# A change to a kernel

A Trainium2 kernel in raw Bass. Each change is traced through the code before it is run; then its result is given, and at the end why.

## The inputs

The reference program's inputs, by name, type and shape:

~~~text
L0_attn_x: float32 [8, 256, 128]
L0_attn_in_w: float32 [256, 128]
L0_attn_in_b: float32 [256]
L0_attn_conv_w: float32 [256, 1, 4]
L0_attn_conv_b: float32 [256]
L0_attn_xp_w: float32 [32, 256]
L0_attn_xp_b: float32 [32]
L0_attn_out_w: float32 [128, 16]
L0_attn_out_b: float32 [128]
L0_ffn_w1_w: float32 [512, 128]
L0_ffn_w1_s: float32 [512]
L0_ffn_w2_w: float32 [512, 128]
L0_ffn_w2_s: float32 [512]
L0_ffn_h1_w: float32 [512, 512]
L0_ffn_h1_s: float32 [512]
L0_ffn_h2_w: float32 [512, 512]
L0_ffn_h2_s: float32 [512]
L0_ffn_w3_w: float32 [128, 512]
L0_ffn_w3_s: float32 [128]
L1_attn_wq: float32 [128, 1024]
L1_attn_wk: float32 [128, 1024]
L1_attn_wv: float32 [128, 1024]
L1_attn_wo: float32 [1024, 128]
L1_attn_W1: float32 [16, 64, 64]
L1_attn_b1: float32 [16, 1, 64]
L1_attn_theta: float32 [16, 64, 1]
L1_attn_theta_bias: float32 [16, 1, 1]
L1_attn_alpha: float32 [64]
L1_attn_gamma: float32 [16, 1, 64]
L1_attn_beta: float32 [16, 1, 64]
L1_ffn_gate_w: float32 [8, 128]
L1_ffn_gate_b: float32 [8]
L1_ffn_w1: float32 [8, 128, 512]
L1_ffn_b1: float32 [8, 512]
L1_ffn_w2: float32 [8, 512, 128]
L1_ffn_b2: float32 [8, 128]
L1_ffn_sw1: float32 [128, 512]
L1_ffn_sb1: float32 [512]
L1_ffn_sw2: float32 [512, 128]
L1_ffn_sb2: float32 [128]
~~~

## The kernel

This version passes the check below. Parts that the changes do not touch are left out, as marked.

~~~python
from contextlib import ExitStack
import concourse.bass as bass
from concourse import mybir
F32 = mybir.dt.float32
I32 = mybir.dt.int32
U32 = mybir.dt.uint32
ALU = mybir.AluOpType
ACT = mybir.ActivationFunctionType
AX_X = mybir.AxisListType.X
P = 128
BATCH, SEQ, D = 8, 256, 128
TOK = BATCH * SEQ
NB = 512
NBLK = TOK // NB
BPB = NB // SEQ
HID = 512
KC = HID // P
DI, NST, TAPS = 256, 16, 4
DC = DI // P
PAD = TAPS - 1
NH, HD, CH = 16, 64, 64
NCH = SEQ // CH
NQ = NH // 2
QD = NQ * HD
EXP = 8
NE = EXP + 1
LN_EPS, TTT_EPS, TOPK_EPS = 1e-5, 1e-6, 1e-6
COLS = {}
_at = 0
for _name, _n in (("in_b", DC), ("conv_w", DC * TAPS), ("conv_b", DC), ("w1_s", KC), ("w2_s", KC),
# ... lines 31 to 35 left out
NCOLS = _at
M_CENTER, M_MEAN, M_NEG, M_VAR, M_IDENT = range(5)
class Signal:
    def __init__(self, sem, per):
        self.sem, self.per = sem, per
    def at(self, i, k):
        return i * self.per + (k + self.per)
    def before(self, i, k):
        return i * self.per + k
def build(nc, a, out):
    with ExitStack() as ctx:
        def sb(name, shape, dt=F32):
            return ctx.enter_context(nc.sbuf_tensor(name, shape, dt))
        def sem(name):
            return ctx.enter_context(nc.semaphore(name))
        credited = []
        def signal(name, per):
            s = Signal(sem(name), per)
            credited.append(s)
            return s
        x_sb = sb("x_sb", [P, TOK])
        xn = sb("xn", [P, TOK])
        mats = sb("mats", [P, 5 * P])
        cols = sb("cols", [P, NCOLS])
        eps_ln = sb("eps_ln", [P, 2])
        def mat(n):
            return mats[:, n * P:(n + 1) * P]
        def col(name, k=0, n=1, rows=P):
            return cols[0:rows, COLS[name][0] + k:COLS[name][0] + k + n]
        in_w = sb("in_w", [P, DI])
        l0 = sb("l0", [P, 2 * KC * HID + 2 * HID + KC * D])
        h1 = l0[:, 0:KC * HID].rearrange("p (k n) -> p k n", k=KC)
        h2 = l0[:, KC * HID:2 * KC * HID].rearrange("p (k n) -> p k n", k=KC)
        w1, w2 = (l0[:, 2 * KC * HID + n * HID:2 * KC * HID + (n + 1) * HID] for n in range(2))
        w3 = l0[:, 2 * KC * HID + 2 * HID:].rearrange("p (k n) -> p k n", k=KC)
        xp_w = sb("xp_w", [P, DC, 96])
        xp_row = sb("xp_row", [1, 96 + NB])
        out_w = sb("out_w", [NST, D])
        wq = sb("wq", [P, NH * HD])
        wk = sb("wk", [P, NH * HD])
        wt = sb("wt", [P, NH * HD])
        wo = sb("wo", [P, NQ, D])
        mw1 = sb("mw1", [P, NE, HID])
        mw2 = sb("mw2", [P, NE * KC, D])
        mb2 = sb("mb2", [EXP, D])
        gate_w = sb("gate_w", [P, EXP])
        wqo = sb("wqo", [P, D])
        w_th = sb("w_th", [P, NH])
        be_wo = sb("be_wo", [P, 1])
        w_init = sb("w_init", [P, QD])
        e_init = sb("e_init", [P, NH * HD])
        gg = sb("gg", [P, NH * HD])
        gb = sb("gb", [P, NH * HD])
        work = sb("work", [P, 12288])
        used = [0]
        def cut(n):
            used[0] += n
            assert used[0] <= 12288
            return work[:, used[0] - n:used[0]]
# ... lines 95 to 100 left out
        ssm = cut(5 * NB).rearrange("p (c n) -> p c n", c=5)
# ... lines 102 to 107 left out
        hid = cut(2 * KC * NB).rearrange("p (e f n) -> p e f n", e=2, f=KC)
        xb = sb("xb", [P, NB])
        combT = sb("combT", [EXP, NB])
        comb_bc = sb("comb_bc", [P, EXP, NB])
        xh, gx, eg, esum, ktok = (l0[:, n * NH * HD:(n + 1) * NH * HD] for n in range(5))
        wqT, wkT = comb_bc[:, 0:2], comb_bc[:, 2:4]
        sq2 = sb("sq2", [P, NH * HD])
        ttok = sb("ttok", [P, 2, NH * HD])
        sq = sb("sq", [P, NH * HD])
        wst = sb("wst", [P, BPB, QD])
        macc = sb("macc", [P, NB])
        mtmp = sb("mtmp", [P, NB])
        osb = l0[:, 5 * NH * HD:5 * NH * HD + NB]
        small = sb("small", [P, 400])
        pstat = small[:, 0:16]
        idx = sb("idx", [P, 4, 8], U32)
        ps = ctx.enter_context(nc.psum_tensor("ps", [P, 8 * NB], F32))
        def bank(n, rows=P, a0=0):
            return ps[a0:a0 + rows, n * NB:(n + 1) * NB]
        comb_dram = nc.dram_tensor("comb_dram", (EXP, NB), F32, kind="Internal").ap()
        ld_x, ld_small, ld_a, ld_b, ld_c = (sem(n) for n in ("ld_x", "ld_small", "ld_a", "ld_b", "ld_c"))
        ld_m = sem("ld_m")
        PREP = 12
        CLOADS = 12 * 16
        eps_set, pads_set = sem("eps_set"), sem("pads_set")
        stand, stand_dve = sem("stand"), sem("stand_dve")
        ln_centred, ln_sq, ln_var, ln_sd, ln_rs = (
            sem(n) for n in ("ln_centred", "ln_sq", "ln_var", "ln_sd", "ln_rs"))
        ln_out = signal("ln_out", 1)
# ... lines 137 to 151 left out
        a_o = signal("a_o", 1)
        a_w3 = signal("a_w3", 1)
        a_res = signal("a_res", 2)
        a_step = sem("a_step")
        p_dve, p_pe, p_pool = sem("p_dve"), sem("p_pe"), sem("p_pool")
        b_xb = signal("b_xb", 1)
        b_gate = signal("b_gate", 1)
        b_gz = signal("b_gz", 2)
        b_th = signal("b_th", 2)
        b_comb = signal("b_comb", 1)
        b_ct = signal("b_ct", 1)
        b_ctc = signal("b_ctc", 1)
        b_cst = signal("b_cst", 16)
        b_cbc = signal("b_cbc", 16)
        NRING = 2 * NQ + 6 * NCH + NE * KC
        r_pe = signal("r_pe", NRING)
        RA = 2 * NQ + 4 * NCH + NE * KC
# ... lines 169 to 190 left out
        m_mul = signal("m_mul", NE)
        m_add = signal("m_add", NE - 1)
        t_out = signal("t_out", 1)
        t_res = signal("t_res", 2)
        t_dma = signal("t_dma", 16)
        b_step = sem("b_step")
        BSTEPS = 12 + 17 * NCH
        RING0 = 4
        ring = [("k", q, r_act) for q in range(NQ)]
        def ring_pair(kind, c, who):
            return [(kind, (c, p), who) for p in range(2)]
        def ring_up(e):
            return [("up", (e, f), r_act) for f in range(KC)]
# ... lines 204 to 220 left out
        assert sum(r[2] is r_act for r in ring) == RA
        def ring_bank(kind, which):
            return RING0 + ring_no[(kind, which)] % 3
        def by_parity(t, p):
            return t[:, :].rearrange("p (q h d) -> p h q d", h=2, d=HD)[:, p]
        def by_batch(t):
            return t.rearrange("p (b c k) -> p b c k", b=BPB, c=NCH)
        def by_chunk(t):
            return t.rearrange("p (c b k) -> p b c k", b=BPB, c=NCH)
        def over_d(t):
            return t.unsqueeze(2).to_broadcast([P, NQ, HD])
        def qd(t):
            return t.rearrange("p (q d) -> p q d", q=NQ)
        def blk(i):
            return bass.ds(i * NB, NB)
        block = ctx.enter_context(nc.Block())
        @block.sync
        def _(sp):
            for s in credited:
                sp.sem_inc(s.sem, s.per)
            sp.dma_start(mats[:, :], a["mats"]).then_inc(ld_x, 16)
            sp.dma_start(x_sb[:, :], a["xT"]).then_inc(ld_x, 16)
            sp.dma_start(cols[:, :], a["cols"]).then_inc(ld_small, 16)
            sp.dma_start(in_w[:, :], a["in_w"]).then_inc(ld_a, 16)
            sp.dma_start(w1[:, :], a["w1"]).then_inc(ld_a, 16)
            sp.dma_start(w2[:, :], a["w2"]).then_inc(ld_a, 16)
            sp.dma_start(xp_w[:, :, :], a["xp_w"]).then_inc(ld_a, 16)
            sp.dma_start(xp_row[:, :], a["xp_row"]).then_inc(ld_a, 16)
            sp.dma_start(out_w[:, :], a["out_w"]).then_inc(ld_a, 16)
            sp.dma_start(h1[:, :, :], a["h1"]).then_inc(ld_b, 16)
            sp.dma_start(h2[:, :, :], a["h2"]).then_inc(ld_b, 16)
            sp.dma_start(w3[:, :, :], a["w3"]).then_inc(ld_b, 16)
            for dst, name in ((wq, "wq"), (wk, "wk"), (wt, "wv"), (mb2, "mb2"), (gate_w, "gate_w"),
                              (w_init, "w_init")):
                sp.dma_start(dst[:, :], a[name]).then_inc(ld_c, 16)
            sp.dma_start(e_init[:, :], a["e_init"]).then_inc(ld_c, 16)
            sp.dma_start(wo[:, :, :], a["wo"]).then_inc(ld_c, 16)
            sp.dma_start(gg[:, :], a["gamma_row"].partition_broadcast(P)).then_inc(ld_c, 16)
            sp.dma_start(gb[:, :], a["beta_row"].partition_broadcast(P)).then_inc(ld_c, 16)
            sp.dma_start(comb_bc[:, 0:2, :], a["wqT"]).then_inc(ld_c, 16)
            sp.dma_start(comb_bc[:, 2:4, :], a["wkT"]).then_inc(ld_c, 16)
            sp.dma_start(mw1[:, :, :], a["mw1"]).then_inc(ld_m, 16)
            sp.dma_start(mw2[:, :, :], a["mw2"]).then_inc(ld_m, 16)
            with sp.Fori(0, NBLK) as i:
                sp.wait_ge(b_ctc.sem, b_ctc.at(i, 1))
                sp.wait_ge(b_cbc.sem, b_cbc.before(i, 16))
                sp.dma_start(comb_dram, combT[:, :]).then_inc(b_cst.sem, 16)
                sp.wait_ge(b_cst.sem, b_cst.at(i, 16))
                sp.wait_ge(m_mul.sem, m_mul.before(i, NE))
                sp.dma_start(comb_bc[:, :, :], comb_dram.partition_broadcast(P)).then_inc(b_cbc.sem, 16)
                sp.wait_ge(t_res.sem, t_res.at(i, 2))
                sp.dma_start(out[:, bass.ds(i * NB, NB)], osb[:, :]).then_inc(t_dma.sem, 16)
            sp.wait_ge(t_dma.sem, t_dma.at(NBLK - 1, 16))
        @block.gpsimd
        def _(pool):
            pool.memset(eps_ln[:, 0:1], LN_EPS).then_inc(eps_set, 1)
            pool.memset(eps_ln[:, 1:2], TTT_EPS).then_inc(eps_set, 1)
            pool.memset(hpad[:, :, :, 0:PAD], 0.0).then_inc(pads_set, 1)
            pool.memset(small[:, 384:400], -0.5).then_inc(eps_set, 1)
            pool.wait_ge(eps_set, 3)
            pool.wait_ge(ld_c, CLOADS)
            pool.tensor_tensor(wt[:, :], wk[:, :], wt[:, :], ALU.subtract).then_inc(p_pool, 1)
            pool.tensor_tensor(gb[:, :], gg[:, :], gb[:, :], ALU.mult).then_inc(p_pool, 1)
            pool.wait_ge(p_pool, 2)
            pool.tensor_tensor(wt[:, :], wt[:, :], gg[:, :], ALU.mult).then_inc(p_pool, 1)
            pool.wait_ge(p_pool, 3)
            pool.tensor_tensor(gg[:, :], gg[:, :], gg[:, :], ALU.mult).then_inc(p_pool, 1)
            pool.wait_ge(p_pool, 4)
            with pool.Fori(0, NBLK) as i:
                def query_deviations(c):
                    pool.wait_ge(q_ve.sem, q_ve.at(i, c + 1))
                    pool.tensor_tensor(small[:, 240:256], small[:, 224:240], small[:, 384:400],
                                       ALU.pow).then_inc(q_r.sem, 1)
                for c in range(NCH):
                    pool.wait_ge(z_ve.sem, z_ve.at(i, c + 1))
                    pool.wait_ge(w_dve.sem, w_dve.before(i, 2 * c + 2) if c == 0 else w_dve.at(i, 2 * c))
                    pool.tensor_tensor(small[:, 16:32], small[:, 0:16], small[:, 384:400],
                                       ALU.pow).then_inc(z_r.sem, 1)
                    h = slice(0, QD)
                    pool.wait_ge(z_xh.sem, z_xh.at(i, 2 * c + 1))
                    pool.tensor_tensor(qd(gx[:, h]), qd(xh[:, h]), by_parity(gg, 0),
                                       ALU.mult).then_inc(z_gm.sem, 1)
                    pool.wait_ge(z_gm.sem, z_gm.at(i, c + 1))
                    pool.wait_ge(r_dve.sem, r_dve.at(i, taken_no[("t", (c, 0))]))
                    pool.tensor_tensor(gx[:, h], gx[:, h], ttok[:, c % 2, h], ALU.add).then_inc(z_gx.sem, 1)
                    if c:
                        query_deviations(c - 1)
                    pool.wait_ge(z_s2.sem, z_s2.at(i, c + 1))
                    pool.tensor_tensor(qd(sq[:, h]), qd(xh[:, h]), over_d(small[:, 48:56]),
                                       ALU.mult).then_inc(z_u.sem, 1)
                    if c:
                        pool.wait_ge(q_pe.sem, q_pe.at(i, 2 * c))
                    for p in range(2):
                        pool.wait_ge(z_eg.sem, z_eg.at(i, 2 * c + 1 + p))
                        pool.tensor_tensor(by_parity(esum, 1 - p), by_parity(e_init if c == 0 else esum, 1 - p),
                                           by_parity(eg, 1 - p), ALU.add).then_inc(z_es.sem, 1)
                query_deviations(NCH - 1)
        @block.tensor
        def _(pe):
            def layernorm(turn):
                base = turn * NBLK
                with pe.Fori(0, NBLK) as i:
                    pe.matmul(ps[:, bass.ds(i * 2 * NB, NB)], mat(M_CENTER), x_sb[:, blk(i)],
                              start=True, stop=True).then_inc(ln_centred, 1)
                with pe.Fori(0, NBLK) as i:
                    pe.wait_ge(ln_sq, i + base + 1)
                    pe.matmul(ps[:, bass.ds(i * 2 * NB + NB, NB)], mat(M_MEAN), lsq[:, bass.ds(i * 2 * NB, NB)],
                              start=True, stop=True).then_inc(ln_var, 1)
            pe.wait_ge(ld_x, 32)
            layernorm(0)
            pe.wait_ge(ln_out.sem, ln_out.at(NBLK - 1, 1))
            pe.wait_ge(ld_a, 6 * 16)
            with pe.Fori(0, NBLK) as i:
                for m in range(DC):
                    pe.wait_ge(a_g2.sem, a_g2.before(i, 2 + m + 1))
                    pe.matmul(bank(m), in_w[:, m * P:(m + 1) * P], xn[:, blk(i)],
                              start=True, stop=True).then_inc(a_in.sem, 1)
                for m in range(KC):
                    b = (2 + 2 * m) % 8
                    if m == 0:
                        pe.wait_ge(a_res.sem, a_res.before(i, 2))
                    if m == 1:
                        pe.wait_ge(a_g2.sem, a_g2.before(i, 2))
                    if m == 3:
                        pe.wait_ge(a_pad.sem, a_pad.at(i, DC))
                    pe.matmul(bank(b), w1[:, m * P:(m + 1) * P], xn[:, blk(i)], start=True, stop=True)
                    pe.matmul(bank(b + 1), w2[:, m * P:(m + 1) * P], xn[:, blk(i)],
                              start=True, stop=True).then_inc(a_w12.sem, 1)
                pe.wait_ge(ld_b, 3 * 16)
                pe.wait_ge(a_u.sem, a_u.at(i, 2))
                for k in range(KC):
                    pe.wait_ge(a_u.sem, a_u.at(i, k + 1))
                    for m in range(KC):
                        mm = pe.matmul(bank(2 + m), h1[:, k, m * P:(m + 1) * P], u0[:, k],
                                       start=(k == 0), stop=(k == KC - 1), skip_group_check=True)
                        if k == KC - 1:
                            mm.then_inc(a_h1.sem, 1)
                for k in range(KC):
                    pe.wait_ge(a_g1.sem, a_g1.at(i, k + 1))
                    for m in range(KC):
                        mm = pe.matmul(bank((6 + m) % 8), h2[:, k, m * P:(m + 1) * P], g1[:, k],
                                       start=(k == 0), stop=(k == KC - 1), skip_group_check=True)
                        if k == KC - 1:
                            mm.then_inc(a_h2.sem, 1)
                pe.wait_ge(a_hs.sem, a_hs.at(i, DC))
                for k in range(DC):
                    pe.matmul(bank(3, 96), xp_w[:, k], hs[:, k], start=(k == 0), stop=False)
                pe.matmul(bank(3, 96), xp_row[:, 0:96], xp_row[:, 96:96 + NB], start=False,
                          stop=True).then_inc(a_xp.sem, 1)
                for k in range(KC):
                    pe.wait_ge(a_g2.sem, a_g2.at(i, k + 1))
                    mm = pe.matmul(bank(2), w3[:, k], g2[:, k], start=(k == 0), stop=(k == KC - 1))
                mm.then_inc(a_w3.sem, 1)
                pe.wait_ge(a_y.sem, a_y.at(i, BPB))
                pe.matmul(bank(4), out_w[:, :], ssm[0:NST, 4], start=True, stop=True).then_inc(a_o.sem, 1)
            pe.wait_ge(ld_c, CLOADS)
            for q in range(NQ):
                pe.matmul(bank(6)[:, 0:P], wqT[:, q // 4, (q % 4) * P:(q % 4 + 1) * P], wo[:, q],
                          start=(q == 0), stop=(q == NQ - 1))
            for q in range(NQ):
                pe.matmul(bank(7)[:, 0:1], wo[:, q], col("beta", q), start=(q == 0), stop=(q == NQ - 1))
            for q in range(NQ):
                mm = pe.matmul(bank(7)[:, NH:2 * NH].rearrange("p (h q) -> p q h", h=2)[:, q],
                               wkT[:, q // 4, (q % 4) * P:(q % 4 + 1) * P], col("theta", 2 * q, 2),
                               start=True, stop=True)
            mm.then_inc(p_pe, 1)
            pe.wait_ge(a_res.sem, a_res.at(NBLK - 1, 2))
            pe.wait_ge(p_dve, 3)
            layernorm(1)
            pe.wait_ge(ln_out.sem, ln_out.at(2 * NBLK - 1, 1))
            pe.wait_ge(p_dve, PREP)
            pe.wait_ge(p_pool, 4)
            pe.wait_ge(ld_m, 2 * 16)
            with pe.Fori(0, NBLK) as i:
                def free(kind, which):
                    n = ring_no[(kind, which)] - 3
                    if n < 0:
                        n = max(m for m in range(-3, 0) if (m + NRING) % 3 == (n + 3) % 3)
                    k, w, s = ring[n]
                    pe.wait_ge(s.sem, (s.before if n < 0 else s.at)(i, taken_no[(k, w)]))
                    return bank(ring_bank(kind, which))
                def tokens(c):
                    return xb[:, c * P:(c + 1) * P]
                def project_targets(c):
                    for p in range(2):
                        pe.matmul(free("t", (c, p)), tokens(c), by_parity(wt, p), start=True,
                                  stop=True).then_inc(r_pe.sem, 1)
                def turn(kind, c, pair):
                    for s in range(2):
                        to = free(kind, (c, s))
                        for n in range(4):
                            mm = pe.transpose(to[:, n * P:(n + 1) * P], pair(4 * s + n), mat(M_IDENT))
                        mm.then_inc(r_pe.sem, 1)
                def turn_queries(c):
                    pe.wait_ge(q_n.sem, q_n.at(i, 2 * c + 2))
                    turn("v", c, lambda q: sq2[:, q * P:(q + 1) * P])
                def up(e):
                    for f in range(KC):
                        pe.matmul(free("up", (e, f)), mw1[:, e, f * P:(f + 1) * P], xn[:, blk(i)],
                                  start=True, stop=True).then_inc(r_pe.sem, 1)
                def down(e):
                    pe.wait_ge(m_mul.sem, m_mul.at(i, e) if e else m_mul.before(i, NE))
                    for f in range(KC):
                        pe.wait_ge(r_act.sem, r_act.at(i, taken_no[("up", (e, f))]))
                        mm = pe.matmul(bank(7), mw2[:, e * KC + f], hid[:, e % 2, f], start=(f == 0),
                                       stop=(f == KC - 1))
                    mm.then_inc(m_pe.sem, 1)
                def through(to, sums, x, w, c, done):
                    for p in range(2):
                        pe.matmul(bank(to + p), mat(M_NEG), by_parity(sums, p), start=True, stop=False,
                                  skip_group_check=True)
                        for q in range(NQ):
                            for b in range(BPB):
                                r = slice(64 * p, 64 * p + 64)
                                at = (to + p) * NB + q * HD
                                fr = c * P + b * CH
                                mm = pe.matmul(ps[64 * b:64 * b + 64, at:at + HD], x[r, q, fr:fr + CH],
                                               w(r, b, q), start=False, stop=True, skip_group_check=True)
                        mm.then_inc(done.sem, 1)
                pe.wait_ge(b_xb.sem, b_xb.at(i, 1))
                pe.wait_ge(t_res.sem, t_res.before(i, 2))
                for j in range(NB // P):
                    pe.matmul(ps[:, j * EXP:(j + 1) * EXP], xb[:, j * P:(j + 1) * P], gate_w[:, :],
                              start=True, stop=True)
                for c in range(NCH):
                    mm = pe.matmul(ps[:, 64 + c * NH:64 + (c + 1) * NH], tokens(c), w_th[:, :],
                                   start=True, stop=True)
                mm.then_inc(b_gate.sem, 1)
                for q in range(NQ):
                    pe.matmul(free("k", q), wk[:, q * P:(q + 1) * P], xb[:, :], start=True,
                              stop=True).then_inc(r_pe.sem, 1)
                pe.wait_ge(b_comb.sem, b_comb.at(i, 1))
                for j in range(NB // P):
                    mm = pe.transpose(ps[0:EXP, NB + j * P:NB + (j + 1) * P],
                                      small[:, 96 + 8 * j:104 + 8 * j], mat(M_IDENT))
                mm.then_inc(b_ct.sem, 1)
                project_targets(0)
                pe.wait_ge(b_gz.sem, b_gz.at(i, 2))
                pe.wait_ge(b_ctc.sem, b_ctc.at(i, 1))
                def keys_through(c):
                    if c:
                        pe.wait_ge(z_es.sem, z_es.at(i, 2 * c))
                        pe.wait_ge(w_dve.sem, w_dve.at(i, 2 * c))
                        through(0, esum, xkT, lambda r, b, q: wst[r, b, q * HD:(q + 1) * HD], c, z_pe)
                    else:
                        pe.wait_ge(r_act.sem, r_act.at(i, taken_no[("k", NQ - 1)]))
                        through(0, e_init, xkT, lambda r, b, q: w_init[r, q * HD:(q + 1) * HD], c, z_pe)
                def queries_through(c):
                    pe.wait_ge(w_dve.sem, w_dve.at(i, 2 * c + 2))
                    pe.wait_ge(z_es.sem, z_es.at(i, 2 * c + 2))
                    if c == 0:
                        pe.wait_ge(r_act.sem, r_act.at(i, taken_no[("q", NQ - 1)]))
                    through(2, esum, xqT, lambda r, b, q: wst[r, b, q * HD:(q + 1) * HD], c, q_pe)
                keys_through(0)
                for q in range(NQ):
                    pe.matmul(free("q", q), wq[:, q * P:(q + 1) * P], xb[:, :], start=True,
                              stop=True).then_inc(r_pe.sem, 1)
                for c in range(NCH):
                    turn("kt", c, lambda q: xkT[:, q, c * P:(c + 1) * P])
                    if c + 1 < NCH:
# ... lines 481 to 489 left out
                    for b in range(BPB):
                        for q in range(NQ):
                            for p in range(2):
                                r = slice(64 * b, 64 * b + 64)
                                nat = slice((2 * q + p) * HD, (2 * q + p + 1) * HD)
                                mm = pe.matmul(ps[64 * p:64 * p + 64, (2 + b) * NB + q * HD:(2 + b) * NB + (q + 1) * HD],
                                               ktok[r, nat], eg[r, nat], start=True, stop=True,
                                               skip_group_check=True)
                        mm.then_inc(w_pe.sem, 1)
                    down(2 * c + 1)
                    if c + 1 < NCH:
# ... lines 501 to 513 left out
            def layernorm(turn):
                base = turn * NBLK
                with act.Fori(0, NBLK) as i:
                    act.wait_ge(ln_centred, i + base + 1)
                    act.activation(lsq[:, bass.ds(i * 2 * NB, NB)], ps[:, bass.ds(i * 2 * NB, NB)],
                                   ACT.Square).then_inc(ln_sq, 1)
                with act.Fori(0, NBLK) as i:
                    act.wait_ge(ln_var, i + base + 1)
                    act.activation(lsq[:, bass.ds(i * 2 * NB + NB, NB)], ps[:, bass.ds(i * 2 * NB + NB, NB)],
                                   ACT.Sqrt, bias=eps_ln[:, 0:1]).then_inc(ln_sd, 1)
# ... lines 524 to 559 left out
                def take(kind, which):
                    act.wait_ge(r_pe.sem, r_pe.at(i, ring_no[(kind, which)] + 1))
                    return bank(ring_bank(kind, which))
                def keys_by_token(c):
                    for p in range(2):
                        src = take("kt", (c, p))
                        act.wait_ge(w_pe.sem, w_pe.at(i, 2 * c) if c else w_pe.before(i, 2 * NCH))
                        act.activation(ktok[:, p * QD:(p + 1) * QD], src, ACT.Copy).then_inc(r_act.sem, 1)
                def queries_turned(c):
                    for s in range(2):
                        act.activation(xqT[:, 4 * s:4 * s + 4, c * P:(c + 1) * P],
                                       take("v", (c, s)).rearrange("p (q t) -> p q t", q=4),
                                       ACT.Copy).then_inc(r_act.sem, 1)
                def query_squares(c):
                    for p in range(2):
                        act.wait_ge(q_pe.sem, q_pe.at(i, 2 * c + p + 1))
                        act.activation(sq2[:, p * QD:(p + 1) * QD], bank(2 + p), ACT.Square)\
                            .then_inc(q_sq.sem, 1)
                def gelus(e):
                    act.wait_ge(m_pe.sem, m_pe.at(i, e - 1) if e >= 2 else m_pe.before(i, NE))
                    for f in range(KC):
                        act.activation(hid[:, e % 2, f], take("up", (e, f)), ACT.Gelu,
                                       bias=col("b1", e * KC + f)).then_inc(r_act.sem, 1)
# ... lines 583 to 611 left out
        def _(dve):
            tt, ts, stt = dve.tensor_tensor, dve.tensor_scalar, dve.scalar_tensor_tensor
            def layernorm(turn):
                base = turn * NBLK
                with dve.Fori(0, NBLK) as i:
                    dve.wait_ge(ln_sd, i + base + 1)
                    dev = lsq[:, bass.ds(i * 2 * NB + NB, NB)]
                    dve.reciprocal(dev, dev).then_inc(ln_rs, 1)
                with dve.Fori(0, NBLK) as i:
                    dve.wait_ge(ln_rs, i + base + 1)
                    dev = lsq[:, bass.ds(i * 2 * NB + NB, NB)]
                    o = by_chunk(xn[:, blk(i)]) if turn else xn[:, blk(i)]
                    centred = ps[:, bass.ds(i * 2 * NB, NB)]
                    tt(o, by_batch(centred) if turn else centred, by_batch(dev) if turn else dev, ALU.mult)\
                        .then_inc(ln_out.sem, 1)
# ... lines 627 to 661 left out
            def step(ins):
                done[0] += 1
                ins.then_inc(p_dve, 1)
                dve.wait_ge(p_dve, done[0])
            dve.wait_ge(ld_c, CLOADS)
            dve.wait_ge(p_pe, 1)
            step(dve.tensor_copy(wqo[:, :], bank(6)[:, 0:P]))
# ... lines 669 to 684 left out
            assert done[0] == PREP
            layernorm(1)
            dve.wait_ge(ln_out.sem, ln_out.at(2 * NBLK - 1, 1))
            dve.wait_ge(p_pool, 4)
            with dve.Fori(0, NBLK) as i:
                n_steps = [0]
                def link(ins):
                    n_steps[0] += 1
                    ins.then_inc(b_step, 1)
                    dve.wait_ge(b_step, i * BSTEPS + n_steps[0])
                def link_later(ins):
                    n_steps[0] += 1
                    return ins.then_inc(b_step, 1) and n_steps[0]
                def after(n):
                    dve.wait_ge(b_step, i * BSTEPS + n)
                def take(kind, which):
                    dve.wait_ge(r_pe.sem, r_pe.at(i, ring_no[(kind, which)] + 1))
                    return bank(ring_bank(kind, which))
                def targets(c):
                    for p in range(2):
                        src = take("t", (c, p))
                        tt(qd(ttok[:, c % 2, p * QD:(p + 1) * QD]), qd(src), by_parity(gb, p),
                           ALU.add).then_inc(r_dve.sem, 1)
                def query_variances(c):
                    v2 = small[:, 224:240]
                    for p in range(2):
                        dve.wait_ge(q_sq.sem, q_sq.at(i, 2 * c + p + 1))
                        ins = dve.tensor_reduce(v2[:, 8 * p:8 * p + 8], qd(sq2[:, p * QD:(p + 1) * QD]), AX_X, ALU.add)
                    link(ins)
                    ts(v2, v2, 1.0 / HD, TTT_EPS, ALU.mult, ALU.add).then_inc(q_ve.sem, 1)
                def normalise_queries(c):
                    dve.wait_ge(q_r.sem, q_r.at(i, c + 1))
                    for p in range(2):
                        tt(by_parity(sq2, p), qd(bank(2 + p)), over_d(small[:, 240 + 8 * p:248 + 8 * p]),
                           ALU.mult).then_inc(q_n.sem, 1)
                def mix(e):
                    dve.wait_ge(m_pe.sem, m_pe.at(i, e + 1))
                    if e == 0:
                        dve.wait_ge(b_cbc.sem, b_cbc.at(i, 16))
                        dve.wait_ge(t_res.sem, t_res.before(i, 2))
                        tt(macc[:, :], bank(7), comb_bc[:, 0], ALU.mult).then_inc(m_mul.sem, 1)
                        return
                    if e >= 2:
                        dve.wait_ge(m_add.sem, m_add.at(i, e - 1))
                    if e < EXP:
                        tt(mtmp[:, :], bank(7), comb_bc[:, e], ALU.mult).then_inc(m_mul.sem, 1)
                    else:
                        ts(mtmp[:, :], bank(7), col("sb2"), 0.1, ALU.add, ALU.mult).then_inc(m_mul.sem, 1)
                    dve.wait_ge(m_mul.sem, m_mul.at(i, e + 1))
                    tt(macc[:, :], macc[:, :], mtmp[:, :], ALU.add).then_inc(m_add.sem, 1)
                dve.tensor_copy(xb[:, :], xn[:, blk(i)]).then_inc(b_xb.sem, 1)
                dve.wait_ge(b_gate.sem, b_gate.at(i, 1))
                tt(small[:, 224:256].rearrange("p (j e) -> p j e", e=EXP),
                   ps[:, 0:32].rearrange("p (j e) -> p j e", e=EXP),
                   col("gate_b", 0, EXP).unsqueeze(1).to_broadcast([P, 4, EXP]), ALU.add).then_inc(b_gz.sem, 1)
                tt(small[:, 256:320].rearrange("p (c h) -> p c h", h=NH),
                   ps[:, 64:128].rearrange("p (c h) -> p c h", h=NH),
                   col("theta_bias", 0, NH).unsqueeze(1).to_broadcast([P, NCH, NH]), ALU.add).then_inc(b_gz.sem, 1)
                dve.wait_ge(b_th.sem, b_th.at(i, 2))
                score = small[:, 320:352]
# ... lines 745 to 849 left out
def kernel(**v):
# ... lines 851 to 854 left out
    def A(n):
        return v["L0_attn_" + n]
    def M(n):
        return v["L0_ffn_" + n]
    def T(n):
        return v["L1_attn_" + n]
    def E(n):
        return v["L1_ffn_" + n]
    f = np.float32
    def chunks(w, n):
        return w.reshape(n, P, -1).transpose(1, 0, 2)
# ... lines 866 to 870 left out
    packed = {
# ... lines 872 to 879 left out
        "alpha": np.tile(T("alpha"), 2).reshape(P, 1),
        "inv_index": np.tile(f(1) / np.arange(1, CH + 1, dtype=f), 2).reshape(P, 1),
# ... lines 882 to 887 left out
        at, n = COLS[name]
# ... lines 889 to 893 left out
    xp_w = np.zeros((P, DC, 96), f)
    xw = A("xp_w").T.reshape(DC, P, 2 * NST).transpose(1, 0, 2)
    xp_w[:, :, 0:16], xp_w[:, :, 32:48], xp_w[:, :, 64:80] = xw[:, :, 0:16], xw[:, :, 16:32], 1
    xp_row = np.zeros((1, 96 + NB), f)
    xp_row[0, 0:16], xp_row[0, 32:48], xp_row[0, 96:] = A("xp_b")[0:16], A("xp_b")[16:32], 1
    e_init = np.zeros((P, NH * HD), f)
    e_init[0] = e_init[64] = T("b1").reshape(NH * HD)
    arrays = {
        "xT": A("x").reshape(TOK, D).T, "mats": mats, "cols": cols,
        "in_w": A("in_w").T, "w1": M("w1_w").T, "w2": M("w2_w").T,
        "h1": chunks(M("h1_w").T, KC), "h2": chunks(M("h2_w").T, KC), "w3": chunks(M("w3_w").T, KC),
        "xp_w": xp_w, "xp_row": xp_row, "out_w": A("out_w").T,
        "wq": T("wq"), "wk": T("wk"), "wv": T("wv"), "wo": chunks(T("wo"), NQ),
        "wqT": chunks(T("wq").T, NQ).reshape(P, 2, NB), "wkT": chunks(T("wk").T, NQ).reshape(P, 2, NB),
        "gamma_row": T("gamma").reshape(NH * HD), "beta_row": T("beta").reshape(NH * HD),
        "w_init": T("W1").reshape(NQ, P, HD).transpose(1, 0, 2).reshape(P, QD),
        "e_init": e_init,
# ... lines 911 to 916 left out
    for name, x in arrays.items():
        x = np.ascontiguousarray(x)
        fed["in_" + name] = x
        aps[name] = nc.dram_tensor("in_" + name, x.shape, mybir.dt.from_np(x.dtype), kind="ExternalInput").ap()
    out = nc.dram_tensor("out", (D, TOK), F32, kind="ExternalOutput").ap()
# ... lines 922 to 925 left out
~~~

## The check

Each version is built for the chip and then run in the instruction-level simulator with its race detector on. The run must end, and the outputs must be finite and agree with the reference within bounds. A version can fail by a data race, a semaphore race, a deadlock, NaN or inf, wrong values, a read of memory that it has not written, or a refusal by the build. The simulator fills memory that was never written with NaN and refuses most reads of bytes that still belong to an earlier tile.

## Change 1, to the kernel above

~~~diff
--- before.py
+++ after.py
@@ -2,7 +2,7 @@
 import concourse.bass as bass
 from concourse import mybir
 F32 = mybir.dt.float32
-I32 = mybir.dt.int32
+F32R = mybir.dt.float32r
 U32 = mybir.dt.uint32
 ALU = mybir.AluOpType
 ACT = mybir.ActivationFunctionType
@@ -24,6 +24,8 @@
 QD = NQ * HD
 EXP = 8
 NE = EXP + 1
+NSPLIT = 1
+MIXES = 2
 LN_EPS, TTT_EPS, TOPK_EPS = 1e-5, 1e-6, 1e-6
 COLS = {}
 _at = 0
@@ -57,31 +59,27 @@
         xn = sb("xn", [P, TOK])
         mats = sb("mats", [P, 5 * P])
         cols = sb("cols", [P, NCOLS])
-        eps_ln = sb("eps_ln", [P, 2])
         def mat(n):
             return mats[:, n * P:(n + 1) * P]
         def col(name, k=0, n=1, rows=P):
             return cols[0:rows, COLS[name][0] + k:COLS[name][0] + k + n]
-        in_w = sb("in_w", [P, DI])
         l0 = sb("l0", [P, 2 * KC * HID + 2 * HID + KC * D])
         h1 = l0[:, 0:KC * HID].rearrange("p (k n) -> p k n", k=KC)
         h2 = l0[:, KC * HID:2 * KC * HID].rearrange("p (k n) -> p k n", k=KC)
         w1, w2 = (l0[:, 2 * KC * HID + n * HID:2 * KC * HID + (n + 1) * HID] for n in range(2))
         w3 = l0[:, 2 * KC * HID + 2 * HID:].rearrange("p (k n) -> p k n", k=KC)
-        xp_w = sb("xp_w", [P, DC, 96])
-        xp_row = sb("xp_row", [1, 96 + NB])
-        out_w = sb("out_w", [NST, D])
-        wq = sb("wq", [P, NH * HD])
-        wk = sb("wk", [P, NH * HD])
-        wt = sb("wt", [P, NH * HD])
+        wq = sb("wq", [P, 2, NH * HD], F32R)
+        wk = sb("wk", [P, 2, NH * HD], F32R)
+        wt = sb("wt", [P, 2, NH * HD], F32R)
+        mw1_s = sb("mw1_s", [P, 2, NSPLIT, HID], F32R)
+        xb_s = sb("xb_s", [P, 2, NB], F32R)
         wo = sb("wo", [P, NQ, D])
-        mw1 = sb("mw1", [P, NE, HID])
+        mw1 = sb("mw1", [P, NE - NSPLIT, HID])
         mw2 = sb("mw2", [P, NE * KC, D])
         mb2 = sb("mb2", [EXP, D])
         gate_w = sb("gate_w", [P, EXP])
         wqo = sb("wqo", [P, D])
         w_th = sb("w_th", [P, NH])
-        be_wo = sb("be_wo", [P, 1])
         w_init = sb("w_init", [P, QD])
         e_init = sb("e_init", [P, NH * HD])
         gg = sb("gg", [P, NH * HD])
@@ -108,9 +106,8 @@
         hid = cut(2 * KC * NB).rearrange("p (e f n) -> p e f n", e=2, f=KC)
         xb = sb("xb", [P, NB])
         combT = sb("combT", [EXP, NB])
-        comb_bc = sb("comb_bc", [P, EXP, NB])
+        comb_bc = sb("comb_bc", [P, MIXES, NB])
         xh, gx, eg, esum, ktok = (l0[:, n * NH * HD:(n + 1) * NH * HD] for n in range(5))
-        wqT, wkT = comb_bc[:, 0:2], comb_bc[:, 2:4]
         sq2 = sb("sq2", [P, NH * HD])
         ttok = sb("ttok", [P, 2, NH * HD])
         sq = sb("sq", [P, NH * HD])
@@ -119,14 +116,27 @@
         mtmp = sb("mtmp", [P, NB])
         osb = l0[:, 5 * NH * HD:5 * NH * HD + NB]
         small = sb("small", [P, 400])
+        in_w = xb[:, 0:DI]
+        xp_w = xb[:, DI:DI + DC * 96].rearrange("p (k n) -> p k n", k=DC)
+        xp_b = mtmp[0:1, 0:96]
+        ones = macc[0:1, :]
+        out_w = mtmp[0:NST, P:P + D]
         pstat = small[:, 0:16]
+        be_wo = small[:, 381:382]
+        eps_ln = small[:, 379:381]
+        wqT = ttok[:, 0].rearrange("p (q n) -> p q n", q=NQ)
+        wkT = ttok[:, 1].rearrange("p (q n) -> p q n", q=NQ)
+        wk_f, wq_f, wv_f = sq2[:, :], sq[:, :], wst[:, :, :].rearrange("p b n -> p (b n)")
+        mw1_f = [comb_bc[:, n] for n in range(MIXES)]
+        mw1_f += [t[:, n * HID:(n + 1) * HID] for t in (wk_f, wq_f, wv_f) for n in range(2)]
         idx = sb("idx", [P, 4, 8], U32)
         ps = ctx.enter_context(nc.psum_tensor("ps", [P, 8 * NB], F32))
         def bank(n, rows=P, a0=0):
             return ps[a0:a0 + rows, n * NB:(n + 1) * NB]
         comb_dram = nc.dram_tensor("comb_dram", (EXP, NB), F32, kind="Internal").ap()
         ld_x, ld_small, ld_a, ld_b, ld_c = (sem(n) for n in ("ld_x", "ld_small", "ld_a", "ld_b", "ld_c"))
-        ld_m = sem("ld_m")
+        ld_m, ld_s = sem("ld_m"), sem("ld_s")
+        P_FREE, P_POOL = 9, 10 + 2 * NSPLIT
         PREP = 12
         CLOADS = 12 * 16
         eps_set, pads_set = sem("eps_set"), sem("pads_set")
@@ -154,7 +164,7 @@
         a_res = signal("a_res", 2)
         a_step = sem("a_step")
         p_dve, p_pe, p_pool = sem("p_dve"), sem("p_pe"), sem("p_pool")
-        b_xb = signal("b_xb", 1)
+        b_xb = signal("b_xb", 3)
         b_gate = signal("b_gate", 1)
         b_gz = signal("b_gz", 2)
         b_th = signal("b_th", 2)
@@ -162,7 +172,7 @@
         b_ct = signal("b_ct", 1)
         b_ctc = signal("b_ctc", 1)
         b_cst = signal("b_cst", 16)
-        b_cbc = signal("b_cbc", 16)
+        b_cbc = signal("b_cbc", 16 * EXP)
         NRING = 2 * NQ + 6 * NCH + NE * KC
         r_pe = signal("r_pe", NRING)
         RA = 2 * NQ + 4 * NCH + NE * KC
@@ -241,33 +251,40 @@
             sp.dma_start(mats[:, :], a["mats"]).then_inc(ld_x, 16)
             sp.dma_start(x_sb[:, :], a["xT"]).then_inc(ld_x, 16)
             sp.dma_start(cols[:, :], a["cols"]).then_inc(ld_small, 16)
-            sp.dma_start(in_w[:, :], a["in_w"]).then_inc(ld_a, 16)
+            sp.dma_start(in_w, a["in_w"]).then_inc(ld_a, 16)
             sp.dma_start(w1[:, :], a["w1"]).then_inc(ld_a, 16)
             sp.dma_start(w2[:, :], a["w2"]).then_inc(ld_a, 16)
             sp.dma_start(xp_w[:, :, :], a["xp_w"]).then_inc(ld_a, 16)
-            sp.dma_start(xp_row[:, :], a["xp_row"]).then_inc(ld_a, 16)
-            sp.dma_start(out_w[:, :], a["out_w"]).then_inc(ld_a, 16)
+            sp.dma_start(xp_b, a["xp_b"]).then_inc(ld_a, 16)
+            sp.dma_start(ones, a["ones"]).then_inc(ld_a, 16)
+            sp.dma_start(out_w, a["out_w"]).then_inc(ld_a, 16)
             sp.dma_start(h1[:, :, :], a["h1"]).then_inc(ld_b, 16)
             sp.dma_start(h2[:, :, :], a["h2"]).then_inc(ld_b, 16)
             sp.dma_start(w3[:, :, :], a["w3"]).then_inc(ld_b, 16)
-            for dst, name in ((wq, "wq"), (wk, "wk"), (wt, "wv"), (mb2, "mb2"), (gate_w, "gate_w"),
-                              (w_init, "w_init")):
-                sp.dma_start(dst[:, :], a[name]).then_inc(ld_c, 16)
+            for dst, name in ((wq_f, "wq"), (wk_f, "wk"), (wv_f, "wv"), (mb2[:, :], "mb2"),
+                              (gate_w[:, :], "gate_w"), (w_init[:, :], "w_init")):
+                sp.dma_start(dst, a[name]).then_inc(ld_c, 16)
             sp.dma_start(e_init[:, :], a["e_init"]).then_inc(ld_c, 16)
             sp.dma_start(wo[:, :, :], a["wo"]).then_inc(ld_c, 16)
             sp.dma_start(gg[:, :], a["gamma_row"].partition_broadcast(P)).then_inc(ld_c, 16)
             sp.dma_start(gb[:, :], a["beta_row"].partition_broadcast(P)).then_inc(ld_c, 16)
-            sp.dma_start(comb_bc[:, 0:2, :], a["wqT"]).then_inc(ld_c, 16)
-            sp.dma_start(comb_bc[:, 2:4, :], a["wkT"]).then_inc(ld_c, 16)
-            sp.dma_start(mw1[:, :, :], a["mw1"]).then_inc(ld_m, 16)
+            sp.dma_start(ttok[:, 0], a["wqT"]).then_inc(ld_c, 16)
+            sp.dma_start(ttok[:, 1], a["wkT"]).then_inc(ld_c, 16)
+            if NSPLIT < NE:
+                sp.dma_start(mw1[:, :, :], a["mw1"][:, NSPLIT:, :]).then_inc(ld_m, 16)
             sp.dma_start(mw2[:, :, :], a["mw2"]).then_inc(ld_m, 16)
+            sp.wait_ge(p_pool, P_FREE)
+            for e in range(NSPLIT):
+                sp.dma_start(mw1_f[e], a["mw1"][:, e, :]).then_inc(ld_s, 16)
             with sp.Fori(0, NBLK) as i:
                 sp.wait_ge(b_ctc.sem, b_ctc.at(i, 1))
-                sp.wait_ge(b_cbc.sem, b_cbc.before(i, 16))
+                sp.wait_ge(b_cbc.sem, b_cbc.before(i, 16 * EXP))
                 sp.dma_start(comb_dram, combT[:, :]).then_inc(b_cst.sem, 16)
                 sp.wait_ge(b_cst.sem, b_cst.at(i, 16))
-                sp.wait_ge(m_mul.sem, m_mul.before(i, NE))
-                sp.dma_start(comb_bc[:, :, :], comb_dram.partition_broadcast(P)).then_inc(b_cbc.sem, 16)
+                for e in range(EXP):
+                    sp.wait_ge(m_mul.sem, m_mul.before(i, NE) if e < MIXES else m_mul.at(i, e - MIXES + 1))
+                    sp.dma_start(comb_bc[:, e % MIXES, :],
+                                 comb_dram[e].partition_broadcast(P)).then_inc(b_cbc.sem, 16)
                 sp.wait_ge(t_res.sem, t_res.at(i, 2))
                 sp.dma_start(out[:, bass.ds(i * NB, NB)], osb[:, :]).then_inc(t_dma.sem, 16)
             sp.wait_ge(t_dma.sem, t_dma.at(NBLK - 1, 16))
@@ -279,13 +296,26 @@
             pool.memset(small[:, 384:400], -0.5).then_inc(eps_set, 1)
             pool.wait_ge(eps_set, 3)
             pool.wait_ge(ld_c, CLOADS)
-            pool.tensor_tensor(wt[:, :], wk[:, :], wt[:, :], ALU.subtract).then_inc(p_pool, 1)
-            pool.tensor_tensor(gb[:, :], gg[:, :], gb[:, :], ALU.mult).then_inc(p_pool, 1)
-            pool.wait_ge(p_pool, 2)
-            pool.tensor_tensor(wt[:, :], wt[:, :], gg[:, :], ALU.mult).then_inc(p_pool, 1)
-            pool.wait_ge(p_pool, 3)
-            pool.tensor_tensor(gg[:, :], gg[:, :], gg[:, :], ALU.mult).then_inc(p_pool, 1)
-            pool.wait_ge(p_pool, 4)
+            done = [0]
+            def step(ins):
+                done[0] += 1
+                ins.then_inc(p_pool, 1)
+                pool.wait_ge(p_pool, done[0])
+            def split(to, src):
+                step(pool.tensor_copy(to[:, 0], src))
+                step(pool.tensor_tensor(to[:, 1], src, to[:, 0], ALU.subtract))
+            split(wq, wq_f)
+            split(wk, wk_f)
+            step(pool.tensor_tensor(wv_f, wk_f, wv_f, ALU.subtract))
+            step(pool.tensor_tensor(gb[:, :], gg[:, :], gb[:, :], ALU.mult))
+            step(pool.tensor_tensor(wk_f, wv_f, gg[:, :], ALU.mult))
+            split(wt, wk_f)
+            step(pool.tensor_tensor(gg[:, :], gg[:, :], gg[:, :], ALU.mult))
+            for e in range(NSPLIT):
+                if e == 0:
+                    pool.wait_ge(ld_s, 16 * NSPLIT)
+                split(mw1_s[:, :, e], mw1_f[e])
+            assert done[0] == P_POOL
             with pool.Fori(0, NBLK) as i:
                 def query_deviations(c):
                     pool.wait_ge(q_ve.sem, q_ve.at(i, c + 1))
@@ -329,7 +359,7 @@
             pe.wait_ge(ld_x, 32)
             layernorm(0)
             pe.wait_ge(ln_out.sem, ln_out.at(NBLK - 1, 1))
-            pe.wait_ge(ld_a, 6 * 16)
+            pe.wait_ge(ld_a, 7 * 16)
             with pe.Fori(0, NBLK) as i:
                 for m in range(DC):
                     pe.wait_ge(a_g2.sem, a_g2.before(i, 2 + m + 1))
@@ -365,23 +395,23 @@
                 pe.wait_ge(a_hs.sem, a_hs.at(i, DC))
                 for k in range(DC):
                     pe.matmul(bank(3, 96), xp_w[:, k], hs[:, k], start=(k == 0), stop=False)
-                pe.matmul(bank(3, 96), xp_row[:, 0:96], xp_row[:, 96:96 + NB], start=False,
+                pe.matmul(bank(3, 96), xp_b, ones, start=False,
                           stop=True).then_inc(a_xp.sem, 1)
                 for k in range(KC):
                     pe.wait_ge(a_g2.sem, a_g2.at(i, k + 1))
                     mm = pe.matmul(bank(2), w3[:, k], g2[:, k], start=(k == 0), stop=(k == KC - 1))
                 mm.then_inc(a_w3.sem, 1)
                 pe.wait_ge(a_y.sem, a_y.at(i, BPB))
-                pe.matmul(bank(4), out_w[:, :], ssm[0:NST, 4], start=True, stop=True).then_inc(a_o.sem, 1)
+                pe.matmul(bank(4), out_w, ssm[0:NST, 4], start=True, stop=True).then_inc(a_o.sem, 1)
             pe.wait_ge(ld_c, CLOADS)
             for q in range(NQ):
-                pe.matmul(bank(6)[:, 0:P], wqT[:, q // 4, (q % 4) * P:(q % 4 + 1) * P], wo[:, q],
+                pe.matmul(bank(6)[:, 0:P], wqT[:, q], wo[:, q],
                           start=(q == 0), stop=(q == NQ - 1))
             for q in range(NQ):
                 pe.matmul(bank(7)[:, 0:1], wo[:, q], col("beta", q), start=(q == 0), stop=(q == NQ - 1))
             for q in range(NQ):
                 mm = pe.matmul(bank(7)[:, NH:2 * NH].rearrange("p (h q) -> p q h", h=2)[:, q],
-                               wkT[:, q // 4, (q % 4) * P:(q % 4 + 1) * P], col("theta", 2 * q, 2),
+                               wkT[:, q], col("theta", 2 * q, 2),
                                start=True, stop=True)
             mm.then_inc(p_pe, 1)
             pe.wait_ge(a_res.sem, a_res.at(NBLK - 1, 2))
@@ -389,7 +419,7 @@
             layernorm(1)
             pe.wait_ge(ln_out.sem, ln_out.at(2 * NBLK - 1, 1))
             pe.wait_ge(p_dve, PREP)
-            pe.wait_ge(p_pool, 4)
+            pe.wait_ge(p_pool, P_POOL)
             pe.wait_ge(ld_m, 2 * 16)
             with pe.Fori(0, NBLK) as i:
                 def free(kind, which):
@@ -401,10 +431,14 @@
                     return bank(ring_bank(kind, which))
                 def tokens(c):
                     return xb[:, c * P:(c + 1) * P]
+                def product(to, left, right):
+                    for n, (l, r) in enumerate(((0, 0), (1, 0), (0, 1))):
+                        mm = pe.matmul(to, left(l), right(r), start=(n == 0), stop=(n == 2))
+                    return mm
                 def project_targets(c):
                     for p in range(2):
-                        pe.matmul(free("t", (c, p)), tokens(c), by_parity(wt, p), start=True,
-                                  stop=True).then_inc(r_pe.sem, 1)
+                        product(free("t", (c, p)), lambda s: xb_s[:, s, c * P:(c + 1) * P],
+                                lambda s: by_parity(wt[:, s], p)).then_inc(r_pe.sem, 1)
                 def turn(kind, c, pair):
                     for s in range(2):
                         to = free(kind, (c, s))
@@ -416,8 +450,13 @@
                     turn("v", c, lambda q: sq2[:, q * P:(q + 1) * P])
                 def up(e):
                     for f in range(KC):
-                        pe.matmul(free("up", (e, f)), mw1[:, e, f * P:(f + 1) * P], xn[:, blk(i)],
-                                  start=True, stop=True).then_inc(r_pe.sem, 1)
+                        to = free("up", (e, f))
+                        if e < NSPLIT:
+                            mm = product(to, lambda s: mw1_s[:, s, e, f * P:(f + 1) * P], lambda s: xb_s[:, s])
+                        else:
+                            mm = pe.matmul(to, mw1[:, e - NSPLIT, f * P:(f + 1) * P], xb[:, :],
+                                           start=True, stop=True)
+                        mm.then_inc(r_pe.sem, 1)
                 def down(e):
                     pe.wait_ge(m_mul.sem, m_mul.at(i, e) if e else m_mul.before(i, NE))
                     for f in range(KC):
@@ -446,9 +485,10 @@
                     mm = pe.matmul(ps[:, 64 + c * NH:64 + (c + 1) * NH], tokens(c), w_th[:, :],
                                    start=True, stop=True)
                 mm.then_inc(b_gate.sem, 1)
+                pe.wait_ge(b_xb.sem, b_xb.at(i, 3))
                 for q in range(NQ):
-                    pe.matmul(free("k", q), wk[:, q * P:(q + 1) * P], xb[:, :], start=True,
-                              stop=True).then_inc(r_pe.sem, 1)
+                    product(free("k", q), lambda s: wk[:, s, q * P:(q + 1) * P],
+                            lambda s: xb_s[:, s]).then_inc(r_pe.sem, 1)
                 pe.wait_ge(b_comb.sem, b_comb.at(i, 1))
                 for j in range(NB // P):
                     mm = pe.transpose(ps[0:EXP, NB + j * P:NB + (j + 1) * P],
@@ -473,8 +513,8 @@
                     through(2, esum, xqT, lambda r, b, q: wst[r, b, q * HD:(q + 1) * HD], c, q_pe)
                 keys_through(0)
                 for q in range(NQ):
-                    pe.matmul(free("q", q), wq[:, q * P:(q + 1) * P], xb[:, :], start=True,
-                              stop=True).then_inc(r_pe.sem, 1)
+                    product(free("q", q), lambda s: wq[:, s, q * P:(q + 1) * P],
+                            lambda s: xb_s[:, s]).then_inc(r_pe.sem, 1)
                 for c in range(NCH):
                     turn("kt", c, lambda q: xkT[:, q, c * P:(c + 1) * P])
                     if c + 1 < NCH:
@@ -685,7 +725,7 @@
             assert done[0] == PREP
             layernorm(1)
             dve.wait_ge(ln_out.sem, ln_out.at(2 * NBLK - 1, 1))
-            dve.wait_ge(p_pool, 4)
+            dve.wait_ge(p_pool, P_POOL)
             with dve.Fori(0, NBLK) as i:
                 n_steps = [0]
                 def link(ins):
@@ -719,20 +759,24 @@
                            ALU.mult).then_inc(q_n.sem, 1)
                 def mix(e):
                     dve.wait_ge(m_pe.sem, m_pe.at(i, e + 1))
+                    if e < EXP:
+                        dve.wait_ge(b_cbc.sem, b_cbc.at(i, 16 * (e + 1)))
                     if e == 0:
-                        dve.wait_ge(b_cbc.sem, b_cbc.at(i, 16))
                         dve.wait_ge(t_res.sem, t_res.before(i, 2))
                         tt(macc[:, :], bank(7), comb_bc[:, 0], ALU.mult).then_inc(m_mul.sem, 1)
                         return
                     if e >= 2:
                         dve.wait_ge(m_add.sem, m_add.at(i, e - 1))
                     if e < EXP:
-                        tt(mtmp[:, :], bank(7), comb_bc[:, e], ALU.mult).then_inc(m_mul.sem, 1)
+                        tt(mtmp[:, :], bank(7), comb_bc[:, e % MIXES], ALU.mult).then_inc(m_mul.sem, 1)
                     else:
                         ts(mtmp[:, :], bank(7), col("sb2"), 0.1, ALU.add, ALU.mult).then_inc(m_mul.sem, 1)
                     dve.wait_ge(m_mul.sem, m_mul.at(i, e + 1))
                     tt(macc[:, :], macc[:, :], mtmp[:, :], ALU.add).then_inc(m_add.sem, 1)
                 dve.tensor_copy(xb[:, :], xn[:, blk(i)]).then_inc(b_xb.sem, 1)
+                dve.tensor_copy(xb_s[:, 0], xn[:, blk(i)]).then_inc(b_xb.sem, 1)
+                dve.wait_ge(b_xb.sem, b_xb.at(i, 2))
+                tt(xb_s[:, 1], xb[:, :], xb_s[:, 0], ALU.subtract).then_inc(b_xb.sem, 1)
                 dve.wait_ge(b_gate.sem, b_gate.at(i, 1))
                 tt(small[:, 224:256].rearrange("p (j e) -> p j e", e=EXP),
                    ps[:, 0:32].rearrange("p (j e) -> p j e", e=EXP),
@@ -894,17 +938,17 @@
     xp_w = np.zeros((P, DC, 96), f)
     xw = A("xp_w").T.reshape(DC, P, 2 * NST).transpose(1, 0, 2)
     xp_w[:, :, 0:16], xp_w[:, :, 32:48], xp_w[:, :, 64:80] = xw[:, :, 0:16], xw[:, :, 16:32], 1
-    xp_row = np.zeros((1, 96 + NB), f)
-    xp_row[0, 0:16], xp_row[0, 32:48], xp_row[0, 96:] = A("xp_b")[0:16], A("xp_b")[16:32], 1
+    xp_b = np.zeros((1, 96), f)
+    xp_b[0, 0:16], xp_b[0, 32:48] = A("xp_b")[0:16], A("xp_b")[16:32]
     e_init = np.zeros((P, NH * HD), f)
     e_init[0] = e_init[64] = T("b1").reshape(NH * HD)
     arrays = {
         "xT": A("x").reshape(TOK, D).T, "mats": mats, "cols": cols,
         "in_w": A("in_w").T, "w1": M("w1_w").T, "w2": M("w2_w").T,
         "h1": chunks(M("h1_w").T, KC), "h2": chunks(M("h2_w").T, KC), "w3": chunks(M("w3_w").T, KC),
-        "xp_w": xp_w, "xp_row": xp_row, "out_w": A("out_w").T,
+        "xp_w": xp_w, "xp_b": xp_b, "ones": np.ones((1, NB), f), "out_w": A("out_w").T,
         "wq": T("wq"), "wk": T("wk"), "wv": T("wv"), "wo": chunks(T("wo"), NQ),
-        "wqT": chunks(T("wq").T, NQ).reshape(P, 2, NB), "wkT": chunks(T("wk").T, NQ).reshape(P, 2, NB),
+        "wqT": chunks(T("wq").T, NQ).reshape(P, NH * HD), "wkT": chunks(T("wk").T, NQ).reshape(P, NH * HD),
         "gamma_row": T("gamma").reshape(NH * HD), "beta_row": T("beta").reshape(NH * HD),
         "w_init": T("W1").reshape(NQ, P, HD).transpose(1, 0, 2).reshape(P, QD),
         "e_init": e_init,
~~~

### Trace

1. The diff hunk by hunk.
- Constants: `F32R`, `NSPLIT = 1` and `MIXES = 2` are added; `I32` goes.
- Buffers: `wq`, `wk` and `wt` become [P,2,1024] F32R; `mw1_s` and `xb_s` are new; `mw1` keeps 8 experts; `comb_bc` shrinks from 8 slots to 2.
- Aliases: `in_w` and `xp_w` in `xb`; `xp_b` and `out_w` in `mtmp`; `ones` in `macc`; `eps_ln` and `be_wo` in `small`; `wqT` and `wkT` in `ttok`; raw weights in `sq2`, `sq` and `wst`.
- Semaphores: `ld_s` is new, `P_FREE = 9`, `P_POOL` = 12, `b_xb` per 3, `b_cbc` per 128.
- SP: new load targets, one `mw1_f[0]` load, and eight `comb_bc` row DMAs per block.
- Pool: split steps. PE: the three-term `product`, `ld_a` at 7*16, `up` reading `xb`. DVE: `xb_s` and per-expert `b_cbc` waits. Host: `xp_b`, `ones` and reshaped transposes.

2. Does the space fit? In bytes per partition: x_sb and xn 16384; mats 2560 (18944); l0 22528 (41472); wq, wk, wt 24576 (66048); mw1_s and xb_s 8192 (74240); wo 4096 (78336); mw1 16384 (94720); mw2 18432 (113152); mb2, gate_w, wqo, w_th 1120 (114272); w_init 2048 (116320); e_init, gg, gb 12288 (128608); work 49152 (177760); xb and combT 4096 (181856); comb_bc 4096 (185952); sq2 4096 (190048); ttok 8192 (198240); sq 4096 (202336); wst 4096 (206432); macc and mtmp 4096 (210528); small and idx 1728 (212256). The `cols` size is left out. Against about 208 KiB (about 212,800), about 550 bytes remain, or about 140 columns. The names visible in use sum below that, near 130 with guesses for the hidden ones. The exact limit stays partly open.

3. Pool counts. `split(wq)` reaches 2, `split(wk)` 4, the subtraction 5, `gb` 6, `wk_f` product 7, `split(wt)` 9, `gg` 10, and `split(mw1_s)` 12. The assertion `done[0] == P_POOL` holds. At 9 all reads of the raw weights are finished, so P_FREE is right. SP then loads `comb_bc[:, 0]` and Pool waits `ld_s` at 16, the total of one DMA. PE and DVE wait for 12 before their second loops.

4. Are the aliases overwritten early? `ld_a` counts in_w, w1, w2, xp_w, xp_b, ones and out_w: 7 loads, matching `7 * 16`. `in_w` takes 256 columns and `xp_w` 192, ending at 448 of 512. The DVE write to `xb` comes after `ln_out.at(2 * NBLK - 1, 1)`, which follows PE's layernorm(1), itself after every layer-0 matmul in PE order; `macc` and `mtmp` are written later still in the printed lines. `ttok` holds 2*1024 columns, and its reads close at `p_pe` before DVE gets to `targets`. Whether hidden layer-0 or preparation lines use `sq`, `sq2`, `wst` or columns 379 to 381 of `small` as scratch is left out (partly left out: kernel).

5. Are the new operands legal? `product` has both operands in F32R, with three matmuls into one bank, `start` on n == 0 only: K=128, 512 columns, one bank. The splits on Pool touch only SBUF. `by_parity(wt[:, s], p)` gives [P,8,64]. The Trainium skill does not say how float32r output is rounded here. The dropped low-by-low term is small. No refusal follows from the printed lines.

6. `b_xb`: `at(i,k)` is 3i+k+3. In block 0 the credit gives 3, the copies give 4 and 5, the subtraction waits 5 and gives 6; PE waits 4 for the gate and 6 before the products. In block 3 the values are 13, 14 and 15. One engine makes these increments. Reuse of `xb` and `xb_s`: PE's last `up` precedes `down(8)`, and DVE's `mix(8)` waits `m_pe.at(i, 9)` ahead of the next block's copies, as far as the printed order shows. That closes the wider life of `xb` under `up`.

7. Can SP and DVE block each other? For e = 2, SP waits `m_mul.at(i, 1)`, given by `mix(0)`, which needs only row 0. For e = 7 it waits `m_mul.at(i, 6)`, given by `mix(5)`. After that it waits `t_res`. No cycle. Row 2 overwrites slot 0 only once `mix(0)` has read it.

8. Is each row known to have landed when `mix` reads it? SP issues `sp.dma_start(comb_bc[:, e % MIXES, :], comb_dram[e]...).then_inc(b_cbc.sem, 16)` for e = 0 behind `m_mul.before(i, NE)`, and for e = 1 behind the very same wait. No wait stands between the two, so both are in flight. In block 0 the credit puts `b_cbc` at 128; DVE's `mix(0)` waits `b_cbc.at(0, 16)` = 144 and then reads `comb_bc[:, 0]`. The Trainium skill's DMA page states that a DMA's 16 is made of separate increments by engines finishing independently, and that two in-flight DMAs sharing a semaphore let a wait for the first one's total be met by the second one's increments. For example, 12 from row 0 plus 4 from row 1 makes 144 with row 0 incomplete.

9. Does something else order them? Both are on SP's queue, but the same page says DMAs on one queue are not ordered in completion. The earlier `sp.wait_ge(b_cbc.sem, b_cbc.before(i, 16 * EXP))` covers the previous block only. DVE's `m_pe` wait concerns PE, not DMA. So the wait for 144 can be met by different increments. The same recurs further on: row 2 is issued after `mix(0)` with row 1 possibly in flight, while `mix(1)` waits for 160. In block 3, `mix(0)` waits 128*3 + 16 + 128 = 528 under the same conditions.

10. Compare the old form: one DMA per block, guarded by `b_cbc.before(i, 16)`, so a single transfer was outstanding on `b_cbc`. The other multi-load waits printed (`ld_x` 32, `ld_a` 112, `ld_b` 48, `ld_c` 192, `ld_m` 32) all wait for the total, which no partial mix can satisfy. The intermediate counts on `b_cbc` are the new kind.

11. Weighing. Space (step 2) and hidden users of the aliased scratch (step 4) stay partly unseen. The certain structural fault is the shared `b_cbc` count with two DMAs outstanding, present from the first block; what it threatens is a stale read of `comb_bc`, but the race detector should meet it first as a wait that different increments can satisfy. The forecast is a semaphore race, with a pass only if same-queue DMAs are taken as ordered.

Verdict before the run: it fails with a semaphore race (chance of passing: 16 in 100).

### Result

The version failed with a semaphore race.

~~~text
SemaphoreRace: DVE (I-2623) waits for semaphore $147 b_cbc >= 144, which can be met by SP (I-161) (incremented it to 144) and also by SP (I-163) (incremented it to 160): on hardware the wait may pass after either.
~~~

## Trying a fix

Step 8 found it. DVE's wait for 144 is `mix(0)` in block 0 (credit 128 plus 16); SP's I-161 and I-163, reaching 144 and 160, are the row 0 and row 1 loads. Each `comb_bc` slot needs its own counter.

~~~diff
--- before.py
+++ after.py
@@ -173,5 +173,5 @@
         b_ctc = signal("b_ctc", 1)
         b_cst = signal("b_cst", 16)
-        b_cbc = signal("b_cbc", 16 * EXP)
+        b_cbc = [signal("b_cbc%d" % n, 16 * EXP // MIXES) for n in range(MIXES)]
         NRING = 2 * NQ + 6 * NCH + NE * KC
         r_pe = signal("r_pe", NRING)
@@ -279,5 +279,6 @@
             with sp.Fori(0, NBLK) as i:
                 sp.wait_ge(b_ctc.sem, b_ctc.at(i, 1))
-                sp.wait_ge(b_cbc.sem, b_cbc.before(i, 16 * EXP))
+                for s in b_cbc:
+                    sp.wait_ge(s.sem, s.before(i, 16 * EXP // MIXES))
                 sp.dma_start(comb_dram, combT[:, :]).then_inc(b_cst.sem, 16)
                 sp.wait_ge(b_cst.sem, b_cst.at(i, 16))
@@ -285,5 +286,5 @@
                     sp.wait_ge(m_mul.sem, m_mul.before(i, NE) if e < MIXES else m_mul.at(i, e - MIXES + 1))
                     sp.dma_start(comb_bc[:, e % MIXES, :],
-                                 comb_dram[e].partition_broadcast(P)).then_inc(b_cbc.sem, 16)
+                                 comb_dram[e].partition_broadcast(P)).then_inc(b_cbc[e % MIXES].sem, 16)
                 sp.wait_ge(t_res.sem, t_res.at(i, 2))
                 sp.dma_start(out[:, bass.ds(i * NB, NB)], osb[:, :]).then_inc(t_dma.sem, 16)
@@ -761,5 +762,6 @@
                     dve.wait_ge(m_pe.sem, m_pe.at(i, e + 1))
                     if e < EXP:
-                        dve.wait_ge(b_cbc.sem, b_cbc.at(i, 16 * (e + 1)))
+                        s = b_cbc[e % MIXES]
+                        dve.wait_ge(s.sem, s.at(i, 16 * (e // MIXES + 1)))
                     if e == 0:
                         dve.wait_ge(t_res.sem, t_res.before(i, 2))
~~~

Each slot gets four loads and 64 counts a block. Row e + 2 is issued only after `mix(e)`, which has waited for row e's full count, so one load per semaphore is in flight. Block 0 now waits for 80 on each slot, and SP's check before the next store covers both. One more semaphore is used. A left-out use of `b_cbc`, or a fault in left-out scratch or float32r accuracy, likely remains the main risk. Chance of passing: 82 in 100.

The patched version passed the check.

The run confirms that one counter per slot removes the race and that the values agree; it was not run on a chip. The patch cures the fault: rows for the two slots may still overlap, and nothing of the change is given up beyond one more semaphore. In block 0 the 80 of the forecast is each slot's first wait; its later rows wait for 96, 112 and 128. No other printed place needs mending.

## Why change 1 failed

The rule that decides the case comes from the Trainium skill's page on DMA engines: a DMA's 16 is counted by engines that finish independently, so a shared count short of the total of all the loads that may be in flight does not tell which load has landed.

The unrepaired kernel would be open to harm on a chip as well: DVE could multiply by stale or partly loaded `comb_bc[:, 0]`. The page reports such stale partitions on trn2. The first kernel was protected because it sent one `comb_bc` DMA per block, after `b_cbc.before(i, 16)`.

The trace in hindsight. The forecast was right. Steps 8 and 9 decided it, and both hold. Recounting the space sum (212256 bytes), the Pool count of 12, the `b_xb` values and the 528 in block 3 gives the same numbers.

Step 2 guessed "near 130" `cols` columns, and step 4 left scratch use in unseen lines open. The race report comes from a built version that was run, so the space sufficed; it does not settle the doubt about scratch. The patched version, which leaves these buffers alone, fits the build and meets no fault there in the simulator.

To carry over. When one DMA is split into several that increment the same semaphore, check each consumer that waits for an intermediate multiple of 16: the next DMA must be issued after that wait or after the earlier DMA's full count has arrived, which the issuing queue may learn from another engine, as SP does here from `m_mul` for the next load of a slot. DMAs that are to be in flight together each need their own semaphore, unless every wait on a shared one takes the total of them all.
